# A change to a kernel

A Trainium2 kernel in Tile for eight cores. Each change is traced through the code before it is run; then its result is given, and at the end why.

## The inputs

From the reference program:

~~~python
kernel_name = 'mk_xattn_ffn_d1_seqx_r4_02fcbf'
~~~

The reference program's inputs, by name, type and shape, before any split over the cores:

~~~text
x: bfloat16 [8, 256, 256]
ctx_1024: bfloat16 [8, 77, 256]
L0_xattn_wq: bfloat16 [256, 1024]
L0_xattn_wk: bfloat16 [256, 1024]
L0_xattn_wv: bfloat16 [256, 1024]
L0_xattn_wo: bfloat16 [1024, 256]
L0_xattn_bo: bfloat16 [256]
L0_xattn_w1: bfloat16 [256, 1024]
L0_xattn_b1: bfloat16 [1024]
L0_xattn_w2: bfloat16 [1024, 256]
L0_xattn_b2: bfloat16 [256]
L0_xattn_ln1_g: bfloat16 [256]
L0_xattn_ln1_b: bfloat16 [256]
L0_xattn_ln2_g: bfloat16 [256]
L0_xattn_ln2_b: bfloat16 [256]
L0_ffn_router_weight: bfloat16 [16, 256]
L0_ffn_e_bias: bfloat16 [16]
L0_ffn_gate_w: bfloat16 [16, 128, 256]
L0_ffn_up_w: bfloat16 [16, 128, 256]
L0_ffn_down_w: bfloat16 [16, 256, 128]
L0_ffn_sh_gate_w: bfloat16 [256, 256]
L0_ffn_sh_up_w: bfloat16 [256, 256]
L0_ffn_sh_down_w: bfloat16 [256, 256]
~~~

## The kernel

This version passes the check below.

~~~python
from concourse import mybir
from concourse.libnrt import (
    PhysicalAddress,
    get_dma_mask_from_physical,
    logical_to_physical_core_id,
)
BF = mybir.dt.bfloat16
F32 = mybir.dt.float32
ACT = mybir.ActivationFunctionType
ALU = mybir.AluOpType
AX = mybir.AxisListType
EPS = 1e-5
NK = 77
def input_shard_spec():
    return {
        "x": (("core_a", "core_b", "hbm"), None, None),
        "ctx_1024": (("core_a", "core_b", "hbm"), None, None),
    }
def kernel(tc, ins, outs):
    nc = tc.nc
    out = outs[0]
    full = lambda v: v[tuple(slice(None) for _ in v.shape)]
    x, ctx = full(ins["x"]), full(ins["ctx_1024"])
    W = {k[len("L0_xattn_"):]: full(v) for k, v in ins.items() if k.startswith("L0_xattn_")}
    Fw = {k[len("L0_ffn_"):]: full(v) for k, v in ins.items() if k.startswith("L0_ffn_")}
    with tc.sbuf_pool(name="const", bufs=1) as cp, tc.sbuf_pool(name="work", bufs=1) as wp, \
            tc.sbuf_pool(name="rot", bufs=4) as rp, tc.psum_pool(name="ps", bufs=7) as pp, \
            tc.psum_pool(name="pw", bufs=1) as pw:
        T = range(2)
        v, s, g, pe = nc.vector, nc.scalar, nc.gpsimd, nc.tensor
        Eng = mybir.EngineType
        def ps(shape, dt=F32, name="ps"):
            return pp.tile(shape, dt, name=name, tag="ps")
        def wtile(shape, dt, name):
            return wp.tile(shape, dt, name=name)
        xt = wtile([128, 2, 256], BF, "xt")
        ct = wtile([NK, 256], BF, "ct")
        rows = [cp.tile([4, 128], BF, name=f"rows{i}") for i in T]
        wk, wq, wv, w1 = (wtile([128, 2, 1024], BF, n) for n in ("wk", "wq", "wv", "w1"))
        wo, w2 = (wtile([128, 8, 256], BF, n) for n in ("wo", "w2"))
        wo_heads = W["wo"].rearrange("(i r w d) n -> r w d i n", i=4, r=2, w=2)
        def row(eng, w, dst):
            eng.dma_start(out=dst, in_=w.rearrange("(a p) -> a p", p=128))
        def wload(eng, w, t):
            eng.dma_start(out=t[:], in_=w.rearrange("(a p) n -> p a n", p=128))
        bob, b2b = cp.tile([128, 256], BF, name="bob"), cp.tile([128, 256], BF, name="b2b")
        b1r = cp.tile([128, 128], BF, name="b1r")
        v.memset(b1r[:], 0.0)
        row(g, W["ln1_g"], rows[0][0:2])
        row(g, W["ln1_b"], rows[0][2:4])
        nc.sync.dma_start(out=ct[:], in_=ctx[0])
        s.dma_start(out=xt[:], in_=x[0].rearrange("(p t) d -> p t d", t=2))
        def spread_row(w, dst):
            nc.sync.dma_start(out=dst[:], in_=w.unsqueeze(0).to_broadcast([128, 256]))
        for h in range(2):
            c = slice(h * 512, h * 512 + 512)
            nc.sync.dma_start(out=wk[:, :, c], in_=W["wk"].rearrange("(a p) n -> p a n", p=128)[:, :, c])
        for h in range(2):
            c = slice(h * 512, h * 512 + 512)
            nc.sync.dma_start(out=wq[:, :, c], in_=W["wq"].rearrange("(a p) n -> p a n", p=128)[:, :, c])
        for w, t in (("wv", wv), ("wo", wo), ("w1", w1), ("w2", w2)):
            if w == "wo":
                for r in range(2):
                    for o in range(2):
                        nc.sync.dma_start(out=wo[64 * r:64 * r + 64, o::2, :], in_=wo_heads[r, o])
            else:
                wload(nc.sync, W[w], t)
            if w == "wv":
                spread_row(W["bo"], bob)
            if w == "wo":
                spread_row(W["b2"], b2b)
                row(nc.sync, W["ln2_g"], rows[1][0:2])
                row(nc.sync, W["ln2_b"], rows[1][2:4])
                row(nc.sync, W["b1"], b1r[0:8])
        eb = wtile([128, 16], BF, "eb")
        nc.sync.dma_start(out=eb[:], in_=Fw["e_bias"].unsqueeze(0).to_broadcast([128, 16]))
        gT = wtile([128, 2, 18 * 128], BF, "gT")
        uT = wtile([128, 2, 18 * 128], BF, "uT")
        dT = wtile([128, 18 * 256], BF, "dT")
        rwT = wtile([128, 2, 16], BF, "rwT")
        gw = Fw["gate_w"].rearrange("e i h -> (e i) h")
        uw = Fw["up_w"].rearrange("e i h -> (e i) h")
        nc.sync.dma_start_transpose(out=rwT[:], in_=Fw["router_weight"])
        nc.sync.dma_start_transpose(out=gT[:, :, 2048:], in_=Fw["sh_gate_w"])
        nc.sync.dma_start_transpose(out=uT[:, :, 2048:], in_=Fw["sh_up_w"])
        nc.sync.dma_start_transpose(out=gT[:, :, 0:2048], in_=gw)
        nc.sync.dma_start_transpose(out=uT[:, :, 0:2048], in_=uw)
        nc.sync.dma_start_transpose(out=dT[:, 4096:].rearrange("p (a b) -> p a b", a=2), in_=Fw["sh_down_w"])
        nc.sync.dma_start_transpose(out=dT[:, 0:4096].unsqueeze(1), in_=Fw["down_w"].rearrange("e h i -> (e h) i"))
        sched = tc.manual_schedule(engines={Eng.SP, Eng.PE, Eng.Activation, Eng.Pool, Eng.DVE})
        sched.__enter__()
        ones = cp.tile([128, 128], BF, name="ones")
        v.memset(ones[:], 1.0)
        ident = cp.tile([128, 128], BF, name="ident")
        g.memset(ident[:], 0.0)
        g.affine_select(out=ident[:], in_=ident[:], compare_op=ALU.not_equal, fill=1.0, base=0,
                        pattern=[[-1, 128]], channel_multiplier=1)
        vf1 = cp.tile([128, 4], F32, name="vf1")
        vf2 = cp.tile([128, 4], F32, name="vf2")
        epst = cp.tile([128, 2], F32, name="epst")
        v.memset(epst[:, 0:1], EPS)
        v.memset(epst[:, 1:2], EPS * EPS)
        mt = cp.tile([128, 8, 64], BF, name="mt")
        rn, rnh = cp.tile([128, 2, 16], F32, name="rn"), cp.tile([128, 2, 16], BF, name="rnh")
        sel = cp.tile([128, 8, 16], BF, name="sel")
        v.memset(sel[:], 0.0)
        self_ = sel[:].rearrange("p a b -> p (a b)")
        v.memset(self_[0:64, 0:127:18], 1.0)
        v.memset(self_[64:128, 1:128:18], 1.0)
        bst = cp.tile([128, 4, 9], F32, name="bst")
        g.memset(bst[:], 0.0)
        g.memset(bst[:, :, 8:9], 256 * EPS)
        nhalf = cp.tile([128, 1], F32, name="nhalf")
        g.memset(nhalf[:], -0.5)
        every = [[wtile([128, 4, 256], BF, f"every{t}{i}") for i in range(2)] for t in T]
        for e in every[0] + every[1]:
            g.memset(e[:], 0.0)
        tie = cp.tile([128, 16], F32, name="tie")
        for i in range(16):
            g.memset(tie[:, i:i + 1], -i * 1e-30)
        warm = pw.tile([128, 256], F32, name="warm", tag="w")
        def fill(n):
            for _ in range(n):
                pe.matmul(warm[:, 0:128], ones[:], ones[:], start=True, stop=True)
        def stats(mv, src, npart):
            st = rp.tile([128, 6], F32, name="st")
            v.bn_stats(st[0:npart], src)
            return lambda: v.bn_aggr(mv, st[0:npart])
        def transposed(src, npart, pool=pp, tag="ps"):
            pt = pool.tile([128, 2, 128], BF, name="pt", tag=tag)
            for kt in range(2):
                pe.transpose(pt[:, kt, 0:npart], src[0:npart, kt * 128:(kt + 1) * 128], ident[0:npart, 0:npart])
            return pt
        def columns(dst, r):
            n = dst.shape[1]
            p = ps([128, n], BF)
            pe.transpose(p[:], r[0:n], ident[0:n, 0:n])
            return lambda: v.tensor_copy(dst[:], p[:])
        def affine(dst, pt, vf, n):
            for kt in range(2):
                v.tensor_scalar(dst[:, kt, :], pt[:, kt, 0:n], vf[:, kt:kt + 1], vf[:, 2 + kt:3 + kt],
                                op0=ALU.mult, op1=ALU.add)
        def affine_s(dst, pt, vf, n):
            for kt in range(2):
                s.activation(dst[:, kt, :], pt[:, kt, 0:n], ACT.Identity, scale=vf[:, kt:kt + 1],
                             bias=vf[:, 2 + kt:3 + kt])
        mvc = wtile([128, 2], F32, "mvc")
        mvx = wtile([128, 2, 2], F32, "mvx")
        sdc, rc = wtile([128, 1], F32, "sdc"), wtile([128, 1], F32, "rc")
        sdx, rx = wtile([128, 2, 2], F32, "sdx"), wtile([128, 2, 2], F32, "rx")
        fill(30)
        stats(mvc[0:NK], ct[:], NK)()
        s.activation(sdc[0:NK], mvc[0:NK, 1:2], ACT.Sqrt, bias=epst[0:NK, 0:1])
        a0 = stats(mvx[:, 0, :], xt[:, 0, :], 128)
        v.reciprocal(rc[0:NK], sdc[0:NK])
        a0()
        def qdeviation(t):
            s.activation(sdx[:, 1, t:t + 1], mvx[:, t, 1:2], ACT.Sqrt, bias=epst[:, 1:2], scale=1.0 + EPS)
        qdeviation(0)
        kz = wtile([128, 256], BF, "kz")
        v.tensor_scalar(kz[0:NK], ct[:], mvc[0:NK, 0:1], rc[0:NK], op0=ALU.subtract, op1=ALU.mult)
        a1 = stats(mvx[:, 1, :], xt[:, 1, :], 128)
        knT = wtile([128, 2, NK], BF, "knT")
        qnT = wtile([128, 2, 256], BF, "qnT")
        pq, xq = {}, {}
        columns(vf1, rows[0])()
        v.reciprocal(rx[:, 1, 0:1], sdx[:, 1, 0:1])
        a1()
        pk = [pp.tile([128, 128], BF, name="pk", tag="ps") for _ in T]
        for kt in T:
            pe.transpose(pk[kt][:, 0:NK], kz[0:NK, kt * 128:(kt + 1) * 128], ident[0:NK, 0:NK])
        s.activation(knT[:, 0, :], pk[0][:, 0:NK], ACT.Identity, scale=vf1[:, 0:1], bias=vf1[:, 2:3])
        qdeviation(1)
        fill(4)
        def qnormal(t):
            qz = wtile([128, 256], BF, f"qz{t}")
            v.tensor_scalar(qz[:], xt[:, t, :], mvx[:, t, 0:1], rx[:, 1, t:t + 1], op0=ALU.subtract, op1=ALU.mult)
            pq[t] = [ps([128, 128], BF) for _ in T]
            for kt in T:
                pe.transpose(pq[t][kt][:], qz[:, kt * 128:(kt + 1) * 128], ident[:])
        def qaffine(t):
            c = slice(t * 128, (t + 1) * 128)
            s.activation(qnT[:, 0, c], pq[t][0][:], ACT.Identity, scale=vf1[:, 0:1], bias=vf1[:, 2:3])
            v.tensor_scalar(qnT[:, 1, c], pq[t][1][:], vf1[:, 1:2], vf1[:, 3:4], op0=ALU.mult, op1=ALU.add)
        def xnormal(t):
            xq[t] = wtile([128, 256], F32, f"xq{t}")
            g.tensor_scalar(xq[t][:], xt[:, t, :], mvx[:, t, 0:1], rx[:, 0, t:t + 1], op0=ALU.subtract, op1=ALU.mult)
        def proj(w, h):
            p = ps([128, 512])
            for kt in range(2):
                pe.matmul(p[0:NK, :], knT[:, kt, :], w[:, kt, h * 512:(h + 1) * 512], start=kt == 0, stop=kt == 1)
            return p
        heads = lambda ap: ap.rearrange("p (h d) -> p h d", d=64)
        kss, kr = wtile([128, 16], F32, "kss"), wtile([128, 16], F32, "kr")
        kn, vsb = wtile([128, 16, 64], BF, "kn"), wtile([128, 1024], BF, "vsb")
        ksq = wtile([128, 8, NK], BF, "ksq")
        def ksquare(h):
            p = ps([128, 4, NK])
            for j in range(4):
                m = 4 * h + j
                for kt in range(2):
                    pe.matmul(p[:, j, :], wk[:, kt, m * 128:(m + 1) * 128], knT[:, kt, :], start=kt == 0, stop=kt == 1)
            return lambda: s.activation(ksq[:, 4 * h:4 * h + 4], p[:], ACT.Square)
        qnormal(0)
        v.tensor_scalar(knT[:, 1, :], pk[1][:, 0:NK], vf1[:, 1:2], vf1[:, 3:4], op0=ALU.mult, op1=ALU.add)
        v.reciprocal(rx[:, 1, 1:2], sdx[:, 1, 1:2])
        sq0 = ksquare(0)
        sq1 = ksquare(1)
        qnormal(1)
        qaffine(0)
        s.activation(sdx[:, 0, :], mvx[:, :, 1], ACT.Sqrt, bias=epst[:, 0:1])
        sq0()
        qaffine(1)
        v.reciprocal(rx[:, 0, :], sdx[:, 0, :])
        sq1()
        xnormal(0)
        xnormal(1)
        xqb = [wtile([128, 256], BF, f"xqb{t}") for t in T]
        xtb = [wtile([128, 256], F32, f"xtb{t}") for t in T]
        qsb, qsq, qn = (wtile([128, 8, 256], BF, n) for n in ("qsb", "qsq", "qn"))
        def qproj(t, i, copy=s.copy):
            p = ps([128, 4, 128])
            for j in range(4):
                m = i * 4 + j
                for kt in range(2):
                    pe.matmul(p[:, j, :], wq[:, kt, m * 128:(m + 1) * 128], qnT[:, kt, t * 128:(t + 1) * 128],
                              start=kt == 0, stop=kt == 1)
            copy(qsb[:, 4 * i:4 * i + 4, t * 128:(t + 1) * 128], p[:])
        def qsquare(eng, t, i):
            c = (slice(None), slice(4 * i, 4 * i + 4), slice(t * 128, (t + 1) * 128))
            eng.tensor_mul(qsq[c], qsb[c], qsb[c])
        def kscale(h):
            v.scalar_tensor_tensor(kn[0:NK, h * 8:h * 8 + 8],
                                   kr[0:NK, h * 8:h * 8 + 8].unsqueeze(2).to_broadcast([NK, 8, 64]), 1e12,
                                   heads(pk[h][0:NK]), op0=ALU.min, op1=ALU.mult)
        def vproj(h):
            p = proj(wv, h)
            s.copy(vsb[0:NK, h * 512:(h + 1) * 512], p[0:NK])
        res = {}
        def residual(t):
            res[t] = ps([128, 256], name=f"res{t}")
            pe.matmul(res[t][:], ident[:], xqb[t][:], start=True, stop=False)
        knf = kn[:].rearrange("p h d -> p (h d)")
        def mtile(h, copy):
            mp = ps([128, 4, 64])
            for j in range(4):
                for r in T:
                    hd_ = 8 * h + 4 * (j // 2) + 2 * r + j % 2
                    c = slice(hd_ * 64, hd_ * 64 + 64)
                    pe.matmul(mp[64 * r:64 * r + 64, j, :], vsb[0:NK, c], knf[0:NK, c], start=True, stop=True,
                              tile_position=(0, 64 * r))
            return lambda: copy(mt[:, 4 * h:4 * h + 4, :], mp[:])
        pk = {0: proj(wk, 0)}
        qproj(0, 0, v.tensor_copy)
        qsquare(v, 0, 0)
        qproj(0, 1)
        kp = ps([128, 16])
        for m in range(8):
            pe.matmul(kp[0:NK, :], ksq[:, m, :], sel[:, m, :], start=m == 0, stop=m == 7)
        s.activation(kss[0:NK], kp[0:NK], ACT.Sqrt)
        v.reciprocal(kr[0:NK], kss[0:NK])
        qproj(1, 0)
        kscale(0)
        qsquare(v, 0, 1)
        qsquare(g, 1, 0)
        qproj(1, 1)
        pk[1] = proj(wk, 1)
        kscale(1)
        vproj(0)
        qsquare(v, 1, 1)
        vproj(1)
        for t in T:
            g.tensor_add(xqb[t][:], xq[t][:], bob[:])
        sp = {}
        def qsum(t):
            sp[t] = ps([128, 16])
            for m in range(8):
                pe.matmul(sp[t][:], qsq[:, m, t * 128:(t + 1) * 128], sel[:, m, :], start=m == 0, stop=m == 7)
        def qroot(t):
            s.activation(rn[:, t, :], sp[t][:], ACT.Sqrt)
        wf = wtile([128, 8, 256], BF, "wf")
        def wfold(h):
            fp = [ps([128, 2, 256], name=f"fp{r}") for r in T]
            for i in T:
                for w in T:
                    for r in T:
                        o = 4 * h + 2 * i + w
                        k = slice(64 * r, 64 * r + 64)
                        pe.matmul(fp[r][64 * w:64 * w + 64, i, :], mt[k, o, :], wo[k, o, :], start=True, stop=True,
                                  tile_position=(64 * r, 64 * w))
            return [lambda copy, r=r: copy(wf[:, 4 * h + r:4 * h + 4:2, :], fp[r][:]) for r in T]
        def qscale(t, i):
            p = ps([128, 4, 128], BF)
            for j in range(4):
                m = i * 4 + j
                for w in T:
                    h = 2 * m + w
                    pe.transpose(p[64 * w:64 * w + 64, j, :], rnh[:, t, h:h + 1].to_broadcast([128, 64]), ident[:],
                                 tile_position=(0, 64 * w))
            c = (slice(None), slice(4 * i, 4 * i + 4), slice(t * 128, (t + 1) * 128))
            return lambda: v.tensor_mul(qn[c], p[:], qsb[c])
        def attn(t, ms=(0, 2, 1, 3, 4, 6, 5, 7)):
            for m in ms:
                pe.matmul(res[t][:], qn[:, m, t * 128:(t + 1) * 128], wf[:, m, :], start=False, stop=m == 7)
        def ln_stats(i, src, pool, between=lambda: None):
            mv = rp.tile([128, 2], F32, name="mv")
            v.bn_stats(bst[:, i, 0:6], src)
            between()
            v.bn_aggr(mv[:], bst[:, i])
            ri = rp.tile([128, 1], F32, name="ri")
            if pool:
                g.tensor_tensor(ri[:], mv[:, 1:2], nhalf[:], op=ALU.pow)
            else:
                s.activation(ri[:], mv[:, 1:2], ACT.Sqrt)
            return mv, ri
        def ln_apply(src, name, mv, ri, *where, late=False):
            z = wtile([128, 256], BF, name)
            v.tensor_scalar(z[:], src[:], mv[:, 0:1], ri[:], op0=ALU.subtract, op1=ALU.mult)
            return z if late else transposed(z, 128, *where)
        def ln_center(src, name, mv):
            c = wtile([128, 256], BF, name)
            v.tensor_scalar_sub(c[:], src[:], mv[:, 0:1])
            return c
        def ln_scale(ri, name):
            d = wtile([128, 128], BF, name)
            v.tensor_scalar_mul(d[:], ident[:], ri[:])
            return d
        def turned(c, d, pool, tag):
            p = pool.tile([128, 2, 128], F32, name="pt", tag=tag)
            for kt in range(2):
                pe.matmul(p[:, kt, :], c[:, kt * 128:(kt + 1) * 128], d[:], start=True, stop=True)
            return p
        def mlp_norm(t, kt, eng, p):
            xnT[t] = xnT.get(t) or wtile([128, 2, 128], BF, f"xnT{t}")
            if eng is s:
                s.activation(xnT[t][:, kt, :], p, ACT.Identity, scale=vf2[:, kt:kt + 1], bias=vf2[:, 2 + kt:3 + kt])
            else:
                v.tensor_scalar(xnT[t][:, kt, :], p, vf2[:, kt:kt + 1], vf2[:, 2 + kt:3 + kt],
                                op0=ALU.mult, op1=ALU.add)
        hp = {}
        def mlp_bias(t, i):
            hp[t, i] = ps([128, 4, 128])
            pe.matmul(hp[t, i][:], b1r[:], ident[:, 4 * i:4 * i + 4].unsqueeze(2).to_broadcast([128, 4, 128]),
                      start=True, stop=False)
        def mlp_in(t, i, n=1):
            p = hp[t, i]
            for kt in range(2):
                for j in range(4):
                    m = 4 * i + j
                    pe.matmul(p[:, j, :], w1[:, kt, m * 128:(m + 1) * 128], xnT[t][:, kt, :],
                              start=False, stop=kt == 1 and j == 3)
            w = 4 // n
            for c in range(0, 4, w):
                s.activation(hT[t][:, 4 * i + c:4 * i + c + w], p[:, c:c + w], ACT.Gelu)
        rb, x1, po = {}, {}, {}
        def mlp_skip(t):
            rb[t] = wtile([128, 256], BF, f"rb{t}")
            v.tensor_add(rb[t][:], res[t][:], xtb[t][:])
        def mlp_out(t, ms=range(8)):
            po[t] = po.get(t) or ps([128, 256])
            for m in ms:
                pe.matmul(po[t][:], hT[t][:, m, :], w2[:, m, :], start=m == 0, stop=False)
        def mlp_base(t):
            pe.matmul(po[t][:], ident[:], rb[t][:], start=False, stop=True)
        def mlp_keep(t):
            x1[t] = wtile([128, 256], F32, f"x1{t}")
            s.copy(x1[t][:], po[t][:])
        def moe_hidden(t, pt, copy):
            hd = wtile([128, 2, 128], BF, f"hd{t}")
            copy(hd[:], pt[:])
            return hd
        def logits(t):
            for kt in range(2):
                pe.matmul(lp[:, t, :], hd[t][:, kt, :], rwT[:, kt, :], start=kt == 0, stop=kt == 1)
        eb2 = cp.tile([128, 16], F32, name="eb2")
        cw = [wtile([128, 16], BF, f"cw{t}") for t in T]
        def route(t):
            f = lambda shape, n: wtile(shape, F32, f"{n}{t}")
            sg, sc, key, wr = (f([128, 16], n) for n in ("sg", "sc", "key", "wr"))
            su, mx = f([128, 4, 2], "su"), f([128, 4, 2], "mx")
            g1, g2, cmp = f([128, 4], "g1"), f([128, 4], "g2"), f([128, 4, 4], "cmp")
            top, ws = f([128, 8], "top"), f([128, 1], "ws")
            s.activation(sg[:], lp[:, t, :], ACT.Tanh, scale=0.5)
            yield
            v.tensor_add(sc[:], sg[:], eb2[:])
            yield
            s4 = sc[:].rearrange("p (g a b) -> p g a b", a=2, b=2)
            v.tensor_tensor(su[:], s4[:, :, :, 0], s4[:, :, :, 1], op=ALU.add)
            v.tensor_tensor(mx[:], s4[:, :, :, 0], s4[:, :, :, 1], op=ALU.max)
            yield
            v.tensor_tensor(g2[:], su[:, :, 0], su[:, :, 1], op=ALU.max)
            v.tensor_tensor(g1[:], mx[:, :, 0], mx[:, :, 1], op=ALU.add)
            yield
            v.tensor_tensor(g1[:], g1[:], g2[:], op=ALU.max)
            v.tensor_scalar_add(sg[:], sg[:], 1.0)
            yield
            v.tensor_tensor(cmp[:], g1[:].unsqueeze(1).to_broadcast([128, 4, 4]),
                            g1[:].unsqueeze(2).to_broadcast([128, 4, 4]), op=ALU.is_gt)
            yield
            v.tensor_reduce(g2[:], cmp[:], axis=AX.X, op=ALU.add)
            yield
            v.scalar_tensor_tensor(key[:].rearrange("p (g a) -> p g a", a=4),
                                   g2[:].unsqueeze(2).to_broadcast([128, 4, 4]), 1.5,
                                   sc[:].rearrange("p (g a) -> p g a", a=4), op0=ALU.is_lt, op1=ALU.mult)
            yield
            v.tensor_add(key[:], key[:], tie[:])
            yield
            v.max(top[:], key[:])
            yield
            v.scalar_tensor_tensor(wr[:], key[:], top[:, 3:4], sg[:], op0=ALU.is_ge, op1=ALU.mult, accum_out=ws[:])
            yield
            v.tensor_scalar(ws[:], ws[:], 2e-20, None, op0=ALU.add)
            yield
            v.reciprocal(ws[:], ws[:])
            yield
            v.tensor_scalar(cw[t][:], wr[:], ws[:], 2.5, op0=ALU.mult, op1=ALU.mult)
        def adv(*rs, n=1):
            for _ in range(n):
                for r in rs:
                    next(r, None)
        hu = [wtile([128, 18, 128], BF, f"hu{t}") for t in T]
        hw = [wtile([128, 16, 128], BF, f"hw{t}") for t in T]
        yo = [wtile([128, 256], BF, f"yo{t}") for t in T]
        def moe_in(t, qd, eng=None, between=lambda: None, after=lambda: None):
            es = [16, 17] if qd == 4 else range(qd * 4, qd * 4 + 4)
            n = len(es)
            gp, up = ps([128, 4, 128]), ps([128, 4, 128])
            for p, wt in ((gp, gT), (up, uT)):
                for j, e in enumerate(es):
                    for kt in range(2):
                        pe.matmul(p[:, j, :], wt[:, kt, e * 128:(e + 1) * 128], hd[t][:, kt, :],
                                  start=kt == 0, stop=kt == 1)
                if p is gp:
                    between()
            sl = rp.tile([128, 4, 128], BF, name="sl", bufs=6)
            s.activation(sl[:, 0:n], gp[:, 0:n], ACT.Silu)
            dst = hu[t][:, es[0]:es[0] + n]
            after()
            if eng:
                us = rp.tile([128, 4, 128], BF, name="us")
                s.copy(us[:, 0:n], up[:, 0:n])
                return lambda: eng.tensor_mul(dst, us[:, 0:n], sl[:, 0:n])
            return lambda: v.tensor_mul(dst, up[:, 0:n], sl[:, 0:n])
        def moe_out(t, steps, n=1):
            w = 256 // n
            y = [ps([128, w], name=f"y{t}{c}") for c in range(n)]
            for es in steps:
                for c in range(n):
                    for e in es:
                        src = hu if e >= 16 else hw
                        pe.matmul(y[c][:], src[t][:, e, :], dT[:, e * 256 + c * w:e * 256 + (c + 1) * w],
                                  start=e == steps[0][0], stop=e == steps[-1][-1])
            def add():
                for c in range(n):
                    o = slice(c * w, (c + 1) * w)
                    v.tensor_add(yo[t][:, o], y[c][:], x1[t][:, o])
            return add
        qsum(0)
        ma = mtile(0, s.copy)
        qsum(1)
        residual(0)
        qroot(0)
        ma()
        qroot(1)
        v.reciprocal(rn[:, 0, :], rn[:, 0, :])
        v.tensor_scalar_min(rnh[:, 0, :], rn[:, 0, :], 1e12)
        v.reciprocal(rn[:, 1, :], rn[:, 1, :])
        v.tensor_scalar_min(rnh[:, 1, :], rn[:, 1, :], 1e12)
        mtile(1, s.copy)()
        wa = wfold(0)
        wa[0](s.copy)
        for t in T:
            g.tensor_add(xtb[t][:], xt[:, t, :], b2b[:])
        wa[1](v.tensor_copy)
        qscale(0, 0)()
        qscale(0, 1)()
        wa = wfold(1)
        wa[0](s.copy)
        wa[1](s.copy)
        qscale(1, 0)()
        cf = columns(vf2, rows[1])
        dummy = wtile([128, 2], F32, "dummy")
        st, pt, hd, xnT = {}, {}, {}, {}
        hT = [wtile([128, 8, 128], BF, f"hT{t}") for t in T]
        attn(0)
        qm = qscale(1, 1)
        st[0] = ln_stats(0, res[0][:], True, cf)
        s.activation(dummy[:, 0:1], epst[:, 0:1], ACT.Gelu)
        qm()
        cz = ln_center(res[0], "z20", st[0][0])
        residual(1)
        attn(1, (0, 2, 1, 3))
        mlp_bias(0, 0)
        mlp_bias(0, 1)
        attn(1, (4, 6, 5, 7))
        mlp_bias(1, 0)
        dg = ln_scale(st[0][1], "d20")
        half = [ps([128, 128]), pw.tile([128, 128], F32, name="half", tag="w")]
        for kt in range(2):
            pe.matmul(half[kt][:], cz[:, kt * 128:(kt + 1) * 128], dg[:], start=True, stop=True)
        mlp_norm(0, 1, s, half[1][:])
        mlp_norm(0, 0, v, half[0][:])
        st[1] = ln_stats(1, res[1][:], True)
        mlp_skip(0)
        cz = ln_center(res[1], "z21", st[1][0])
        mlp_in(0, 0, 2)
        mlp_in(0, 1)
        mlp_bias(1, 1)
        dg = ln_scale(st[1][1], "d21")
        mlp_skip(1)
        mlp_out(0, range(4))
        pt[1] = turned(cz, dg, pw, "w")
        for kt in range(2):
            mlp_norm(1, kt, v, pt[1][:, kt, :])
        mlp_out(0, range(4, 8))
        mlp_base(0)
        mlp_in(1, 0, 2)
        mlp_in(1, 1)
        s.activation(dummy[:, 1:2], epst[:, 0:1], ACT.Silu)
        st[0] = ln_stats(2, po[0][:], True)
        cz = ln_center(po[0], "z30", st[0][0])
        v.tensor_scalar(eb2[:], eb[:], 2.0, 1.0, op0=ALU.mult, op1=ALU.add)
        mlp_out(1, range(4))
        dg = ln_scale(st[0][1], "d30")
        pt[0] = turned(cz, dg, pp, "ps")
        mlp_out(1, range(4, 8))
        mlp_base(1)
        hd[0] = moe_hidden(0, pt[0], v.tensor_copy)
        st[1] = ln_stats(3, po[1][:], True)
        lp = pw.tile([128, 2, 16], F32, name="lp", tag="w")
        logits(0)
        r0, r1 = route(0), route(1)
        adv(r0)
        m04 = moe_in(0, 4)
        mlp_keep(0)
        adv(r0, n=3)
        cz = ln_center(po[1], "z31", st[1][0])
        adv(r0)
        dg = ln_scale(st[1][1], "d31")
        adv(r0)
        m00 = moe_in(0, 0, eng=g)
        m00()
        adv(r0, n=1)
        def hidden1():
            hd[1] = moe_hidden(1, turned(cz, dg, pp, "ps"), s.copy)
        m01 = moe_in(0, 1, eng=g, between=hidden1, after=lambda: (logits(1), adv(r1)))
        m01()
        adv(r0, n=3)
        m02 = moe_in(0, 2, eng=g)
        mlp_keep(1)
        m02()
        bs = [wtile([128, 16, 128], BF, f"bs{t}") for t in T]
        cwd = [[nc.dram_tensor(f"cw_rows{t}{h}", [8, 128], BF) for h in range(2)] for t in T]
        def put(t, h):
            nc.sync.dma_start(out=full(cwd[t][h]).rearrange("e t -> t e"), in_=cw[t][:, 8 * h:8 * h + 8])
        def spread(t, h):
            nc.sync.dma_start(out=bs[t][:, 8 * h:8 * h + 8],
                              in_=full(cwd[t][h]).unsqueeze(0).to_broadcast([128, 8, 128]))
        def weigh(t, qd, eng=v):
            e = slice(4 * qd, 4 * qd + 4)
            eng.tensor_mul(hw[t][:, e], hu[t][:, e], bs[t][:, e])
        adv(r0, r1, n=6)
        put(0, 0)
        put(0, 1)
        m03 = moe_in(0, 3, eng=g)
        m03()
        adv(r1, n=20)
        m10 = moe_in(1, 0)
        put(1, 0)
        spread(0, 0)
        put(1, 1)
        spread(0, 1)
        spread(1, 0)
        spread(1, 1)
        m04()
        m10()
        m11 = moe_in(1, 1, eng=g)
        m11()
        m12 = moe_in(1, 2, eng=g)
        m12()
        m13 = moe_in(1, 3, eng=v)
        m14 = moe_in(1, 4, eng=v)
        weigh(0, 0)
        weigh(0, 1)
        m13()
        weigh(0, 2)
        weigh(0, 3)
        m14()
        ov = out.rearrange("b (p t) d -> t p b d", t=2)
        coll = tc.collective(replica_groups=[list(range(8))], shared_outs=[e[:] for e in every[0] + every[1]], sems=4)
        cc = coll.__enter__()
        def gather(t):
            near, far = cc.sems[2 * t], cc.sems[2 * t + 1]
            parts = ((near, slice(1, 4)), (far, slice(4, 8)))
            nc.sync.dma_start(out=ov[t][:, 0], in_=yo[t][:])
            for arm in tc.SwitchCoreId([Eng.Pool], n=128):
                rank = arm.logical % 8
                phys = [logical_to_physical_core_id(arm.logical - rank + r, arm.node_id_4, trn_type="TRN2")
                        for r in range(8)]
                masks = [get_dma_mask_from_physical(p, phys[0]) for p in phys]
                root = PhysicalAddress.from_phys(phys[0])
                if rank > 0:
                    cc.remote_dma(every[t][rank // 4][:, rank % 4, :], yo[t][:], remote_sem=(near, far)[rank // 4],
                                  pid=root.pnc, routing_id=root.rid, dma_engine_mask=masks[rank])
                else:
                    if t == 0:
                        cc.wait_entry_barrier(synchronizes=[e[:] for e in every[0] + every[1]])
                    for i, (sem, r) in enumerate(parts):
                        cc.wait_inc(sem, sum(m.bit_count() for m in masks[r]), acquire=[every[t][i][:]])
            for i, (sem, r) in enumerate(parts):
                nc.sync.dma_start(out=ov[t][:, r], in_=every[t][i][:, r.start % 4:4])
        y0 = moe_out(0, [[16, 17, *range(16)]])
        weigh(1, 0)
        weigh(1, 1)
        y0()
        gather(0)
        weigh(1, 2)
        weigh(1, 3)
        moe_out(1, [[16, 17, *range(8)], range(8, 16)], 2)()
        gather(1)
        coll.__exit__(None, None, None)
        sched.__exit__(None, None, None)
~~~

## The check

Each version is built for the chip and then run in the instruction-level simulator with its race detector on. The run must end, and the outputs must be finite and agree with the reference within bounds. A version can fail by a data race, a semaphore race, a deadlock, NaN or inf, wrong values, a read of memory that it has not written, or a refusal by the build. The simulator fills memory that was never written with NaN and refuses most reads of bytes that still belong to an earlier tile. Tile gives a tile its slot at its first write; tiles of one tag take their slots in the order in which the code first writes them, while other ready work may be reordered; a deadlock over slots is found when the kernel is built.

## Change 1, to the kernel above

~~~diff
--- before.py
+++ after.py
@@ -45,7 +45,6 @@
             eng.dma_start(out=t[:], in_=w.rearrange("(a p) n -> p a n", p=128))
         bob, b2b = cp.tile([128, 256], BF, name="bob"), cp.tile([128, 256], BF, name="b2b")
         b1r = cp.tile([128, 128], BF, name="b1r")
-        v.memset(b1r[:], 0.0)
         row(g, W["ln1_g"], rows[0][0:2])
         row(g, W["ln1_b"], rows[0][2:4])
         nc.sync.dma_start(out=ct[:], in_=ctx[0])
@@ -71,7 +70,8 @@
                 spread_row(W["b2"], b2b)
                 row(nc.sync, W["ln2_g"], rows[1][0:2])
                 row(nc.sync, W["ln2_b"], rows[1][2:4])
-                row(nc.sync, W["b1"], b1r[0:8])
+                nc.sync.dma_start(out=b1r[:], in_=W["b1"].rearrange("(a p) -> a p", p=128).unsqueeze(0)
+                                  .to_broadcast([16, 8, 128]))
         eb = wtile([128, 16], BF, "eb")
         nc.sync.dma_start(out=eb[:], in_=Fw["e_bias"].unsqueeze(0).to_broadcast([128, 16]))
         gT = wtile([128, 2, 18 * 128], BF, "gT")
@@ -238,8 +238,7 @@
             s.copy(vsb[0:NK, h * 512:(h + 1) * 512], p[0:NK])
         res = {}
         def residual(t):
-            res[t] = ps([128, 256], name=f"res{t}")
-            pe.matmul(res[t][:], ident[:], xqb[t][:], start=True, stop=False)
+            pe.matmul(res[t][:], ident[:], xqb[t][:], start=False, stop=False)
         knf = kn[:].rearrange("p h d -> p (h d)")
         def mtile(h, copy):
             mp = ps([128, 4, 64])
@@ -299,9 +298,10 @@
                                  tile_position=(0, 64 * w))
             c = (slice(None), slice(4 * i, 4 * i + 4), slice(t * 128, (t + 1) * 128))
             return lambda: v.tensor_mul(qn[c], p[:], qsb[c])
-        def attn(t, ms=(0, 2, 1, 3, 4, 6, 5, 7)):
+        def attn(t, ms):
+            res[t] = res.get(t) or ps([128, 256], name=f"res{t}")
             for m in ms:
-                pe.matmul(res[t][:], qn[:, m, t * 128:(t + 1) * 128], wf[:, m, :], start=False, stop=m == 7)
+                pe.matmul(res[t][:], qn[:, m, t * 128:(t + 1) * 128], wf[:, m, :], start=m == 0, stop=m == 7)
         def ln_stats(i, src, pool, between=lambda: None):
             mv = rp.tile([128, 2], F32, name="mv")
             v.bn_stats(bst[:, i, 0:6], src)
@@ -338,10 +338,13 @@
                 v.tensor_scalar(xnT[t][:, kt, :], p, vf2[:, kt:kt + 1], vf2[:, 2 + kt:3 + kt],
                                 op0=ALU.mult, op1=ALU.add)
         hp = {}
-        def mlp_bias(t, i):
-            hp[t, i] = ps([128, 4, 128])
-            pe.matmul(hp[t, i][:], b1r[:], ident[:, 4 * i:4 * i + 4].unsqueeze(2).to_broadcast([128, 4, 128]),
-                      start=True, stop=False)
+        def mlp_bias():
+            for q in range(4):
+                k = slice(32 * q, 32 * q + 32)
+                hp[q // 2, q % 2] = pw.tile([128, 4, 128], F32, name="hp", tag="w") if q == 3 else ps([128, 4, 128])
+                pe.matmul(hp[q // 2, q % 2][:], b1r[k],
+                          ident[k, 32 * q + 4 * (q % 2):32 * q + 4 * (q % 2) + 4].unsqueeze(2).to_broadcast([32, 4, 128]),
+                          start=True, stop=False, tile_position=(32 * q, 0))
         def mlp_in(t, i, n=1):
             p = hp[t, i]
             for kt in range(2):
@@ -458,7 +461,6 @@
         qsum(0)
         ma = mtile(0, s.copy)
         qsum(1)
-        residual(0)
         qroot(0)
         ma()
         qroot(1)
@@ -471,45 +473,42 @@
         wa[0](s.copy)
         for t in T:
             g.tensor_add(xtb[t][:], xt[:, t, :], b2b[:])
-        wa[1](v.tensor_copy)
+        wa[1](s.copy)
         qscale(0, 0)()
         qscale(0, 1)()
         wa = wfold(1)
         wa[0](s.copy)
-        wa[1](s.copy)
-        qscale(1, 0)()
-        cf = columns(vf2, rows[1])
+        wa[1](v.tensor_copy)
         dummy = wtile([128, 2], F32, "dummy")
         st, pt, hd, xnT = {}, {}, {}, {}
         hT = [wtile([128, 8, 128], BF, f"hT{t}") for t in T]
-        attn(0)
-        qm = qscale(1, 1)
+        attn(0, (0, 2, 1, 3))
+        residual(0)
+        cf = columns(vf2, rows[1])
+        attn(0, (4, 6, 5, 7))
         st[0] = ln_stats(0, res[0][:], True, cf)
         s.activation(dummy[:, 0:1], epst[:, 0:1], ACT.Gelu)
-        qm()
+        qm = [qscale(1, 0), qscale(1, 1)]
+        qm[0]()
         cz = ln_center(res[0], "z20", st[0][0])
+        mlp_bias()
+        attn(1, (0, 2, 1, 3))
+        dg = ln_scale(st[0][1], "d20")
+        half = turned(cz, dg, pp, "ps")
+        qm[1]()
         residual(1)
-        attn(1, (0, 2, 1, 3))
-        mlp_bias(0, 0)
-        mlp_bias(0, 1)
         attn(1, (4, 6, 5, 7))
-        mlp_bias(1, 0)
-        dg = ln_scale(st[0][1], "d20")
-        half = [ps([128, 128]), pw.tile([128, 128], F32, name="half", tag="w")]
-        for kt in range(2):
-            pe.matmul(half[kt][:], cz[:, kt * 128:(kt + 1) * 128], dg[:], start=True, stop=True)
-        mlp_norm(0, 1, s, half[1][:])
-        mlp_norm(0, 0, v, half[0][:])
+        mlp_norm(0, 0, v, half[:, 0, :])
+        mlp_norm(0, 1, s, half[:, 1, :])
         st[1] = ln_stats(1, res[1][:], True)
         mlp_skip(0)
         cz = ln_center(res[1], "z21", st[1][0])
         mlp_in(0, 0, 2)
         mlp_in(0, 1)
-        mlp_bias(1, 1)
         dg = ln_scale(st[1][1], "d21")
         mlp_skip(1)
         mlp_out(0, range(4))
-        pt[1] = turned(cz, dg, pw, "w")
+        pt[1] = turned(cz, dg, pp, "ps")
         for kt in range(2):
             mlp_norm(1, kt, v, pt[1][:, kt, :])
         mlp_out(0, range(4, 8))
~~~

### Trace

1. Hunks in diff order.
 - `v.memset(b1r[:], 0.0)` goes.
 - The `b1` load becomes one DMA into all of `b1r` from a `[16, 8, 128]` broadcast view.
 - `residual` no longer creates `res[t]`; its matmul has `start=False`.
 - `attn` creates `res[t]` (tag "ps"), requires `ms`, and starts at `m == 0`.
 - `mlp_bias` becomes one call with four K=32 row-tiled matmuls into three "ps" tiles and one "w" tile.
 - `residual(0)` leaves its early place.
 - In the tail, two copies swap engines, `qscale(1, ·)`, `columns`, `attn`, `residual` and `mlp_bias` are reordered, and `half` and `pt[1]` become `turned(..., pp, "ps")` tiles.

2. The bias load. `W["b1"]` has 1024 elements: the view `(a p) -> a p` is `[8,128]`, and broadcast it is `[16,8,128]`, 16384 elements. `b1r[:]` is `[128,128]`, also 16384. In flat order partition p receives row p % 8. Partition 0 gets row 0, partition 36 row 4, partition 127 row 7. Does any byte stay unwritten after the memset goes? No, all 128 partitions are covered. The destination steps partitions in dim 0 only and names each element once; the repetition is on the source side, which the Trainium skill's DMA page permits. The two sides differ in rank but agree in size; the Trainium skill does not say that a DMA needs equal ranks. This remains a small build risk.

3. `mlp_bias` arithmetic. For q=0, `b1r[0:32]` meets `ident[0:32, 0:4]`: column j selects partition j, b1 row j. For q=1, `ident[32:64, 36:40]` selects partitions 36..39, rows 4..7, for `hp[0,1]`. For q=2, columns 64:68 select rows 0..3 for `hp[1,0]`. For q=3, columns 100:104 within partitions 96:128 select rows 4..7 for `hp[1,1]`. All match `m = 4 * i + j` in `mlp_in`. Other rows meet zeros in `ident` and hold finite values of b1.

4. Are the operands legal? Both start at partition 32q with `tile_position=(32 * q, 0)`; output starts at partition 0 with M=128 and N=4*128=512 F32, one bank. The Trainium skill's TensorE page allows row positions 0/32/64/96 and lists four K=32 row tiles with N=512. Two row tiles into one bank would be a collision, but q=0..3 write four tiles that are live together: three "ps" slots and the only "w" slot. Four banks. Closed by `pw.tile(...) if q == 3 else ps(...)`.

5. Accumulation in `hp`. `start=True` clears the bank's bits in all four quadrants, and the 128-partition, 512-column output sets them. `mlp_in` adds with `start=False`. The smaller K does not reduce the output coverage. Correct.

6. `res` group. For t=0, the order on PE is m=0 (`start=m == 0`), 2, 1, 3, `residual(0)` with `start=False`, a transpose into another bank for `columns`, then 4, 6, 5, 7 with stop. The start occurs once and first. `residual` indexes `res[t]` only after `attn` stored it, for t=1 as well: `attn(1, (0, 2, 1, 3))` precedes `residual(1)`. Each call supplies `ms`. `xqb` comes from the earlier `g.tensor_add`. Sum unchanged.

7. Source readiness. `attn(0, (0,2,1,3))` reads `wf` 0..3 from both copies of `wfold(0)`; 4,6 come from `s.copy` and 5,7 from `v.tensor_copy` of `wfold(1)`, all issued before. `qn` for t=0 comes from `qscale(0,0)()` and `qscale(0,1)()`. For t=1, `qm[0]()` precedes `attn(1, (0,2,1,3))` and `qm[1]()` precedes `attn(1, (4,6,5,7))`. `vf2` is filled by `cf` inside `ln_stats(0, ...)`, before `mlp_norm(0, ...)`.

8. Slots of "ps", seven in all. Does any first write wait for something behind it? After `wfold(1)` is copied, the tiles in order are: res0, cf, q10, q11, hp00, hp01, hp10. That is seven even with nothing released. Then res1 needs one, and `cf` (copied) and q10 (multiplied by `qm[0]()`) are both freed by DVE instructions written before it. `half` takes the other: live are res0, q11, hp00, hp01, hp10, res1, half, exactly seven. q11 is freed only by `qm[1]()`, written after `half`, but it is not needed for `half`. Would strict rotation make res1 wait for res0? In the passing code res0 outlived more than seven later tiles, so slots come from whichever are free, as the free pool describes.

9. Engine order around that point, since `manual_schedule` names all five engines. DVE: bn_stats of res0, `cf` copy, bn_aggr, `qm[0]`, z20, d20, `qm[1]`, norm(0,0), bn_stats of res1. PE: attn(0), q10, q11, four biases, attn(1) first half, half, residual(1), attn(1) second half. The first half of attn(1) waits for `qm[0]`, which waits for q10, earlier on PE. `half` waits for d20, which waits for the Pool `pow`, which waits for bn_aggr. The second half waits for `qm[1]`, which waits only for q11. No edge points backwards; no cycle.

10. Later tiles. po0 follows `mlp_in(0, ·)`; q11 and half are consumed by then, and `mlp_skip(0)` has read res0. pt1 then finds slots too: res1 is freed by `mlp_skip(1)`, and of the biases hp10 alone still holds a "ps" slot. The "w" slot: `warm` ends at `fill(4)`, hp11 is read by Gelu in `mlp_in(1, 1)`, then `lp` first writes in `logits(0)`. Order holds.

11. `half` is now one bank, 2*128*4 = 1024 bytes per partition, read by DVE (`half[:, 0, :]`) and ACT (`half[:, 1, :]`). The Trainium skill's PSUM page says that two engines reading one bank and quadrant collide. Does something order them? Tile tracks dependencies by bank and serializes two engines on one bank of a tensor, so ACT follows DVE. That costs time only. ACT's wait leads to a DVE norm that waits for PE's `half` alone, so no cycle arises.

12. The engine swap: `wa[1](s.copy)` and `wa[1](v.tensor_copy)` each read their own `fp[1]` tile. GpSimd gets no PSUM operand. Pools and SBUF names do not grow; bank total stays 7+1. The collective and `gather` are untouched, so their semaphore counts stand.

13. Weighing. The riskiest accesses are the seventh-slot `half`, which steps 8 and 9 close through `qm[0]()` and the `cf` copy, and the shared bank of `half`, closed by bank-level dependencies. What remains is the unequal rank in the `b1r` DMA, with equal element counts. The forecast is a pass.

Verdict before the run: it passes the check (chance of passing: 84 in 100).

### Result

The version passed the check.

## Why change 1 passed

A near version read memory that it had not written, or went out of bounds:

~~~text
concourse.bass_interp.WorkerFailure: Worker process crashed during simulation: 1 (exit code 1), 2 (exit code 1), 3 (exit code 1), 4 (exit code 1), 5 (exit code 1), 6 (exit code 1), 7 (exit code 1), 8 (exit code 1)
Worker 1 raised ValueError: b1r_121: access pattern [[8192, 2], [1, 512]] at element offset 0, with 2-byte elements, spans bytes [0, 1024) of each partition, counted from the tensor's first byte there, but the tensor's bytes there are [0, 256). On trn2 a run past the end does not wrap into the next partition: it lands on whatever is allocated after the tensor in the same one. Keep the access inside the tensor, or allocate one tensor that covers the whole range
[cut]
~~~

From that version to this one:

~~~diff
--- before.py
+++ after.py
@@ -46,5 +46,4 @@
         bob, b2b = cp.tile([128, 256], BF, name="bob"), cp.tile([128, 256], BF, name="b2b")
         b1r = cp.tile([128, 128], BF, name="b1r")
-        v.memset(b1r[:], 0.0)
         row(g, W["ln1_g"], rows[0][0:2])
         row(g, W["ln1_b"], rows[0][2:4])
@@ -72,8 +71,6 @@
                 row(nc.sync, W["ln2_g"], rows[1][0:2])
                 row(nc.sync, W["ln2_b"], rows[1][2:4])
-                b1_rows = W["b1"].rearrange("(i j p) -> i j p", i=2, p=128)
-                for i in range(2):
-                    nc.sync.dma_start(out=b1r[:].rearrange("(a b p) n -> b a p n", a=2, p=32)[i][:, 0:4],
-                                      in_=b1_rows[i].unsqueeze(0).to_broadcast([2, 4, 128]))
+                nc.sync.dma_start(out=b1r[:], in_=W["b1"].rearrange("(a p) -> a p", p=128).unsqueeze(0)
+                                  .to_broadcast([16, 8, 128]))
         eb = wtile([128, 16], BF, "eb")
         nc.sync.dma_start(out=eb[:], in_=Fw["e_bias"].unsqueeze(0).to_broadcast([128, 16]))
@@ -347,5 +344,5 @@
                 hp[q // 2, q % 2] = pw.tile([128, 4, 128], F32, name="hp", tag="w") if q == 3 else ps([128, 4, 128])
                 pe.matmul(hp[q // 2, q % 2][:], b1r[k],
-                          ident[k, 32 * q:32 * q + 4].unsqueeze(2).to_broadcast([32, 4, 128]),
+                          ident[k, 32 * q + 4 * (q % 2):32 * q + 4 * (q % 2) + 4].unsqueeze(2).to_broadcast([32, 4, 128]),
                           start=True, stop=False, tile_position=(32 * q, 0))
         def mlp_in(t, i, n=1):
~~~

The place most likely to break was the new bias load, because `b1r` has to hold the `b1` rows in all four 32-partition groups. The line that keeps it right is `nc.sync.dma_start(out=b1r[:], ...)`: the destination steps partitions in dim 0 only and stays within 256 bytes per partition (128 elements of 2 bytes). The source `[16, 8, 128]` supplies the same 16384 elements, so partition p gets row p % 8.

The near version wrote `b1r[:].rearrange("(a b p) n -> b a p n", a=2, p=32)[i][:, 0:4]`. There a steps 64 partitions (64 * 128 = 8192 elements) and the four p rows become a later dimension, merged into `[1, 512]`, which is 1024 bytes in a 256-byte row. The message prints exactly `[[8192, 2], [1, 512]]` and says such a run does not wrap. The SBUF and DMA pages of the Trainium skill state the same rule.

Writing all 128 rows also replaces the removed memset. The selector follows the new layout: `32 * q + 4 * (q % 2)` gives columns 0, 36, 64 and 100, which meet rows 0, 4, 0 and 4 of each group of eight. The near version's `32 * q` belonged to its own layout.

The trace in hindsight. Step 2 decided it: all partitions are written through dim 0. Steps 3 to 5 confirm the selector and banks.

Two side statements overreach, without changing the finding. Step 9 says `qm[1]()` "waits only for q11"; `v.tensor_mul(qn[c], p[:], qsb[c])` also reads `qsb`, filled earlier by `qproj`. Step 11 says the DVE norm "waits for PE's `half` alone"; it also reads `vf2` and stands behind `qm[1]()` on DVE.

The pass settles the doubt on unequal DMA ranks in step 2 and the seven-slot count of step 8 for the build. Step 8's free-slot reading of the pool was inferred. For the shared bank in step 11 the run reported no race; whether the simulator models bank collisions is not shown here, and no run on a chip is shown.

To carry over. When a DMA replicates rows into an SBUF tile, check that the destination steps partitions in dim 0 alone and that each run fits the tile's own row bytes; then check that the consumer's selector follows the new row layout.
